# A change to a kernel

A Trainium2 kernel in Tile. Each change is traced through the code before it is run; then its result is given, and at the end why.

## The inputs

From the reference program:

~~~python
kernel_name = 'mk_metaformer_d2_conv_nchw128_e9d46f'
~~~

The reference program's inputs, by name, type and shape:

~~~text
x: float32 [4, 128, 64, 64]
L0_conv_Wq: float32 [128, 128]
L0_conv_bq: float32 [128]
L0_conv_Wk: float32 [128, 128]
L0_conv_bk: float32 [128]
L0_conv_Wv: float32 [128, 128]
L0_conv_bv: float32 [128]
L0_conv_Wo: float32 [128, 128]
L0_conv_bo: float32 [128]
L0_conv_off_dw_w: float32 [32, 1, 7, 7]
L0_conv_off_dw_b: float32 [32]
L0_conv_ln_w: float32 [32]
L0_conv_ln_b: float32 [32]
L0_conv_off_pw_w: float32 [2, 32]
L0_conv_rpe_w: float32 [128, 1, 3, 3]
L0_conv_rpe_b: float32 [128]
L0_ffn_W: float32 [128, 128]
L0_ffn_V: float32 [128, 128]
L0_ffn_gamma: float32 [128]
L0_ffn_beta: float32 [128]
L1_conv_W_in: float32 [8, 128, 512]
L1_conv_conv_w: float32 [8, 256, 4]
L1_conv_conv_b: float32 [8, 256]
L1_conv_W_xproj: float32 [8, 256, 40]
L1_conv_W_dt: float32 [8, 8, 256]
L1_conv_b_dt: float32 [8, 256]
L1_conv_A_log: float32 [8, 256, 16]
L1_conv_D_skip: float32 [8, 256]
L1_conv_W_out: float32 [8, 256, 128]
L1_conv_rms_w: float32 [8, 128]
L1_ffn_gate_w: float32 [64, 128]
L1_ffn_gate_b: float32 [64]
L1_ffn_weight1: float32 [64, 129, 512]
L1_ffn_weight2: float32 [64, 513, 128]
~~~

## The kernel

This version passes the check below. Parts that the changes do not touch are left out, as marked.

~~~python
from contextlib import ExitStack
import concourse.bass as bass
import concourse.tile as tile
from concourse import mybir
from concourse._compat import with_exitstack
from concourse.masks import make_identity
F32 = mybir.dt.float32
AF = mybir.ActivationFunctionType
ALU = mybir.AluOpType
AX = mybir.AxisListType
EXP_LN = "natural_log_exp_and_others"
EXP_TANH = "exp_and_others"
PSUM = bass.MemoryType.PSUM
DRAM = bass.MemoryType.DRAM
P = 128
B = 4
H = W = 64
L = H * W
G = 4
HD = P // G
K = 7
BLK = 512
ROWS = BLK // W
NBLK = L // BLK
TC = 16
KR, KC = ROWS + K - 1, TC + K - 1
NKEY = KR * KC
CH_ROWS = (5, 5, 4)
CHK = CH_ROWS[0] * KC
NPAD = len(CH_ROWS) * CHK
DEPTH = 8
NH = 2
DI = NH * P
NS = 16
RK = 8
DC = 4
TL = 512
NCK = L // TL
E = 64
HID = 512
NHC = HID // P
RT = 64
PRE = 512 + RT
V_BQ, V_BK, V_BV, V_BO, V_DWB, V_LNW, V_LNB, V_RPEB, V_GAMMA, V_BETA, V_GATEB, V_N = range(12)
class Ops:
    def __init__(self, nc, const):
        self.nc = nc
        self.ident = const.tile([P, P], F32, name="ident")
        make_identity(nc, self.ident)
        self.avg = const.tile([P, P], F32, name="avg")
        nc.vector.memset(self.avg, 1.0 / P)
        self.one = const.tile([P, 1], F32, name="one")
        nc.vector.memset(self.one, 1.0)
        self.eps5 = const.tile([P, 1], F32, name="eps5")
        nc.vector.memset(self.eps5, 1e-5)
        self.eps6 = const.tile([P, 1], F32, name="eps6")
        nc.vector.memset(self.eps6, 1e-6)
    def rstd(self, out, var, eps):
        self.nc.scalar.activation(out, var, AF.Ln, bias=eps)
        self.nc.scalar.activation(out, out, AF.Exp, scale=-0.5)
    def norm(self, out, x, n, avg, eps, work, psum, tag="mm"):
        nc = self.nc
        mean = psum.tile([P, n], F32, tag=tag, name="mean")
        nc.tensor.matmul(mean, avg, x, start=True, stop=True)
        xm = work.tile([P, n], F32, tag="xm", name="xm")
        nc.vector.tensor_tensor(xm, x, mean, ALU.subtract)
        sq = work.tile([P, n], F32, tag="sq", name="sq")
        nc.gpsimd.tensor_tensor(sq, xm, xm, ALU.mult)
        var = psum.tile([P, n], F32, tag=tag, name="var")
        nc.tensor.matmul(var, avg, sq, start=True, stop=True)
        r = work.tile([P, n], F32, tag="rstd", name="rstd")
        self.rstd(r, var, eps)
        shape = list(out.shape)
        if len(shape) == 3:
            xm = xm.rearrange("p (a b) -> p a b", a=shape[1])
            r = r.rearrange("p (a b) -> p a b", a=shape[1])
# ... lines 77 to 92 stand in the diff
        nc.sync.dma_start(out=proj, in_=I["proj"])
        wq, wk, wv, wo, wf = (proj[:, i, :] for i in range(5))
        dww = c.tile([P, K * K], F32, name="dww")
        nc.sync.dma_start(out=dww, in_=I["dw"])
        rpe = c.tile([P, 9], F32, name="rpe")
        nc.sync.dma_start(out=rpe, in_=I["rpe"])
        offw = c.tile([P, 2, P], F32, name="offw")
        nc.sync.dma_start(out=offw, in_=I["offw"])
        mask = c.tile([P, 9, NKEY], F32, name="mask")
        nc.sync.dma_start(out=mask, in_=I["mask"])
        def col(i):
            return vec[:, i : i + 1]
        gavg = c.tile([P, P], F32, name="gavg")
# ... lines 106 to 306 stand in the diff
        self.ops, self.wx_d, self.x1_d, self.x2_d = ops, wx_d, x1_d, x2_d
        c = ctx.enter_context(tc.tile_pool(name="rc", bufs=1))
        self.w = ctx.enter_context(tc.tile_pool(name="rw", bufs=2))
        self.ps = ctx.enter_context(tc.tile_pool(name="rps", bufs=1, space=PSUM))
        vt = self.vt = c.tile([P, P], F32, name="vt")
        nc.sync.dma_start(out=vt, in_=I["V"])
        vec = c.tile([P, V_N], F32, name="vec")
        nc.sync.dma_start(out=vec, in_=I["vec"])
        nc.vector.tensor_scalar(vt, vt, 0.5, None, ALU.mult)
        mv = c.tile([P, 2], F32, name="mv")
        nc.vector.bn_aggr(mv, stats.rearrange("p n s -> p (n s)"))
        sc = self.sc = c.tile([P, 1], F32, name="sc")
        ops.rstd(sc, mv[:, 1:2], ops.eps5)
        nc.scalar.preload_act_table_set(EXP_TANH)
        nc.vector.tensor_tensor(sc, sc, vec[:, V_GAMMA : V_GAMMA + 1], ALU.mult)
        sh = self.sh = c.tile([P, 1], F32, name="sh")
        nc.vector.tensor_tensor(sh, mv[:, 0:1], sc, ALU.mult)
        nc.vector.tensor_tensor(sh, vec[:, V_BETA : V_BETA + 1], sh, ALU.subtract)
        half = self.ps.tile([P, RT, B], F32, tag="p", name="half")
        nc.tensor.matmul(half[:, 0, 0:1], vt, ops.one, start=True, stop=True)
        nc.vector.tensor_tensor(sh, sh, half[:, 0, 0:1], ALU.add)
        z0 = c.tile([P, B], F32, name="z0")
        nc.vector.memset(z0, -1.0)
        self.before = z0
        self.got = {}
        self.load(0)
    def load(self, n):
        nc = self.nc
        here = (slice(None), slice(None), slice(n * RT, (n + 1) * RT))
        wx = self.w.tile([P, B, RT], F32, tag="wx", name="wx")
        nc.sync.dma_start(out=wx, in_=self.wx_d[here])
        x1 = self.w.tile([P, B, RT], F32, tag="x1", name="x1")
        nc.sync.dma_start(out=x1, in_=self.x1_d[here])
        nc.scalar.activation(wx, wx, AF.Identity, scale=self.sc, bias=self.sh)
        self.got[n] = wx, x1
    def step(self, t):
        nc = self.nc
        n, k = divmod(t, RT)
        if k == 0:
            self.wx, self.x1 = self.got.pop(n)
            self.p = self.ps.tile([P, RT, B], F32, tag="p", name="p")
            nc.tensor.matmul(
                self.p, self.ops.ident, self.wx.rearrange("p b t -> p t b"), start=True, stop=False,
                skip_group_check=True,
            )
            self.z = self.w.tile([P, RT, B], F32, tag="z", name="z")
        nc.tensor.matmul(
            self.p[:, k, :], self.vt, self.before, start=False, stop=True, skip_group_check=True
        )
        nc.scalar.activation(self.z[:, k, :], self.p[:, k, :], AF.Tanh, scale=0.5)
        self.before = self.z[:, k, :]
        if k == RT // 2 and n + 1 < L // RT:
            self.load(n + 1)
        if k == RT - 1:
            y = self.w.tile([P, RT, B], F32, tag="y", name="y")
            nc.gpsimd.tensor_scalar(y, self.z, 0.5, 0.5, ALU.mult, ALU.add)
            nc.gpsimd.tensor_tensor(self.x1, self.x1, y.rearrange("p t b -> p b t"), ALU.add)
            here = (slice(None), slice(None), slice(n * RT, (n + 1) * RT))
            nc.sync.dma_start(out=self.x2_d[here], in_=self.x1)
W_I, W_Z, W_X, W_DT = 0, DI, 2 * DI, 2 * DI + NH * P
W_OUT, W_GIVEN = 2 * DI + NH * P + P, 2 * DI + 2 * NH * P + P
class Body:
    def __init__(self, ck, l, b):
        self.ck, self.l, self.b = ck, l, b
        self.Cb, self.dA, self.dBx, self.hs = {}, {}, {}, {}
        self.v, self.dtxT, self.xD, self.dt, self.yTs, self.y = {}, {}, {}, {}, {}, {}
def mamba(tc, ops, I, rec, x2_d, x3_d):
    nc = tc.nc
    NSLOT = NS // 2 * NH
    NB = TL // P
    HQ = TL // 2
    SP = NS // 2
    SP_B = SP - 1
    with ExitStack() as ctx:
        c = ctx.enter_context(tc.tile_pool(name="mc", bufs=1))
        wp = ctx.enter_context(tc.tile_pool(name="mwp", bufs=2))
        w1 = ctx.enter_context(tc.tile_pool(name="mw1", bufs=1))
        w = ctx.enter_context(tc.tile_pool(name="mwk", bufs=2))
        w3 = ctx.enter_context(tc.tile_pool(name="mwk3", bufs=3))
        dap = ctx.enter_context(tc.tile_pool(name="mda", bufs=4))
# ... lines 387 to 415 left out
        def bank():
            return psf.tile([P, TL], F32, tag="f", name="f")
# ... lines 418 to 420 left out
        def blocks(ap):
# ... lines 422 to 429 left out
        def start_b(o):
            mean = bank()
            nc.tensor.matmul(mean, ops.avg, o.x2, start=True, stop=True)
            o.xm = w1.tile([P, TL], F32, tag="xm", name="xm")
# ... lines 434 to 442 left out
        def rstd(v, eps):
            r = w1.tile([P, TL], F32, tag="r", name="r")
            nc.scalar.activation(r, v, AF.Ln, bias=eps)
            nc.scalar.activation(v, r, AF.Exp, scale=-0.5)
        def edge(o):
            o.edge = w.tile([P, NH, DC - 1], F32, tag="edge", name="edge")
            part = w.tile([P, NH, DC - 1, DC - 1], F32, tag="part", name="part")
# ... lines 450 to 460 left out
        def proj(o, h):
# ... lines 462 to 466 left out
            at = W_I + h * P
# ... lines 468 to 471 left out
            for k in range(n):
                nc.scalar.activation(
                    o.xc[:, h, k : k + 1], v[:, k : k + 1], AF.Identity, scale=t,
                    bias=o.edge[:, h, k : k + 1],
                )
            nc.scalar.copy(tail[:, o.l, o.b, h, 0:n], v[:, TL - n :])
        def tap(o, h, k):
            x = o.xc[:, h, k:]
            nc.vector.scalar_tensor_tensor(
                x, o.v[h][:, : TL - k], taps[:, o.l, h, DC - 1 - k : DC - k], x, ALU.mult, ALU.add
            )
        def silu(o):
# ... lines 484 to 487 left out
            for h in range(NH):
                pz = bank()
                at = W_Z + h * P
# ... lines 491 to 499 left out
        def xproj(o):
            pd = bank()
            for h in range(NH):
                at = W_X + h * P
# ... lines 504 to 524 left out
        def step_proj(o):
            o.pt = [bank(), bank()]
            for h in range(NH):
                row = slice(h * 64, (h + 1) * 64)
# ... lines 529 to 537 left out
        def step_x(o):
            o.dtx = w1.tile([P, NH, TL], F32, tag="dtx", name="dtx")
            for h in range(NH):
                to = o.dtx[:, h, :].rearrange("p (n q t) -> p n q t", n=NB, q=2)
                nc.gpsimd.tensor_tensor(to, blocks(o.dt[h]), blocks(o.xc[:, h, :]), ALU.mult)
        def turn(o, h):
            o.dtxT[h] = w.tile([P, NB, P], F32, tag="dtxT", name="dtxT")
            p = bank()
            for n in range(NB):
                nc.tensor.transpose(
                    p[:, n * P : (n + 1) * P], o.dtx[:, h, n * P : (n + 1) * P], ops.ident
                )
            nc.scalar.copy(o.dtxT[h].rearrange("p n d -> p (n d)"), p)
# ... lines 551 to 664 left out
        def out_proj(o):
            po = bank()
            for h in range(NH):
                at = W_OUT + h * P
                nc.tensor.matmul(
                    po, o.given[:, at : at + P], o.y[h], start=h == 0, stop=h == NH - 1
                )
            o.sq = w1.tile([P, TL], F32, tag="sq", name="sq")
            nc.scalar.activation(o.sq, po, AF.Square)
            o.pos = w1.tile([P, TL], F32, tag="pos", name="pos")
            nc.scalar.activation(o.pos, po, AF.Copy, scale=rmsw[:, o.l : o.l + 1])
# ... lines 676 to 828 left out
def experts(tc, ops, I, x3_d, out):
    nc = tc.nc
    NT = L // P
    with ExitStack() as ctx:
        c = ctx.enter_context(tc.tile_pool(name="ec", bufs=1))
        big = ctx.enter_context(tc.tile_pool(name="eb", bufs=1))
        w = ctx.enter_context(tc.tile_pool(name="ew", bufs=2))
        wt = ctx.enter_context(tc.tile_pool(name="ewt", bufs=4))
        ps = ctx.enter_context(tc.tile_pool(name="eps", bufs=4, space=PSUM))
        ps_t = ctx.enter_context(tc.tile_pool(name="epst", bufs=2, space=PSUM))
# ... lines 839 to 848 left out
        for pr in range(B // 2):
            lg = big.tile([P, L], F32, tag="lg", name="lg")
            tok = [big.tile([P, NT, P], F32, tag=f"tok{i}", name="tok") for i in range(2)]
            for i in range(NBLK):
                pg = ps.tile([P, BLK], F32, tag="pg", name="pg", bufs=2)
                for k in range(2):
# ... lines 855 to 861 left out
                    pt = ps_t.tile([P, 4, P], F32, tag="pt", name="pt")
# ... lines 863 to 868 left out
            top = w.tile([P, 8], F32, tag="top", name="top")
# ... lines 870 to 872 left out
            tot = w.tile([P, 1], F32, tag="tot", name="tot")
# ... lines 874 to 881 left out
            pk = big.tile([P, NT, P], F32, tag="pk", name="pk")
            for q in range(NT // 4):
                pt = ps_t.tile([P, 4, P], F32, tag="pt", name="pt")
                for n in range(4):
                    o = (4 * q + n) * P
                    nc.tensor.transpose(pt[:, n, :], picks[pr][:, o : o + P], ops.ident)
                nc.scalar.copy(pk[:, 4 * q : 4 * q + 4, :], pt)
            for k in range(2):
                pp = ps.tile([P, E], F32, tag="mm", name="pp")
                for n in range(NT):
                    nc.tensor.matmul(
                        pp, tok[k][:, n, :], pk[:, n, k * E : (k + 1) * E],
# ... lines 894 to 896 left out
        ohT = c.tile([P, B, E], F32, name="ohT")
        NE = 16
        for q in range(E // NE):
            ph = ps.tile([P, NE, NHC, B], F32, tag="mm", name="ph")
            for n in range(NE):
                e = q * NE + n
                w1 = wt.tile([P, HID], F32, tag="w1", name="w1")
                nc.sync.dma_start(out=w1, in_=I["w1"][e, 0:P, :])
                for k in range(NHC):
                    nc.tensor.matmul(
                        ph[:, n, k, :], w1[:, k * P : (k + 1) * P], pooled[:, e, :],
                        start=True, stop=True,
                    )
            hid = w.tile([P, NE, NHC, B], F32, tag="hid", name="hid")
            for k in range(NHC):
                nc.vector.tensor_tensor(
                    hid[:, :, k, :],
                    ph[:, :, k, :],
                    b1[:, k, q * NE : (q + 1) * NE].unsqueeze(2).to_broadcast([P, NE, B]),
                    ALU.add,
                )
            nc.scalar.activation(hid, hid, AF.Gelu)
            po = ps.tile([P, NE, B], F32, tag="mm", name="po")
            for n in range(NE):
                e = q * NE + n
                w2 = wt.tile([P, NHC, P], F32, tag="w2", name="w2")
                nc.sync.dma_start(
                    out=w2, in_=I["w2"][e, 0:HID, :].rearrange("(k p) o -> p k o", p=P)
                )
                for k in range(NHC):
                    nc.tensor.matmul(
                        po[:, n, :], w2[:, k, :], hid[:, n, k, :],
                        start=k == 0, stop=k == NHC - 1,
                    )
            for b in range(B):
                nc.vector.tensor_tensor(
                    ohT[:, b, q * NE : (q + 1) * NE], po[:, :, b], b2[:, q * NE : (q + 1) * NE],
                    ALU.add,
                )
        for pr in range(B // 2):
            pt = ps_t.tile([P, 4, P], F32, tag="pt", name="pt")
            nc.tensor.transpose(
                pt[:, 0, :], ohT[:, 2 * pr : 2 * pr + 2, :].rearrange("p b e -> p (b e)"), ops.ident
            )
            for k in range(2):
                b = 2 * pr + k
                oh = w.tile([P, P], F32, tag="oh", name="oh")
                nc.vector.memset(oh, 0.0)
                nc.vector.tensor_copy(oh[k * E : (k + 1) * E, :], pt[k * E : (k + 1) * E, 0, :])
                for i in range(NBLK):
                    here = (slice(None), b, slice(i * BLK, (i + 1) * BLK))
                    po = ps.tile([P, BLK], F32, tag="mm", name="po")
                    nc.tensor.matmul(
                        po, oh, picks[pr][:, i * BLK : (i + 1) * BLK], start=True, stop=True
                    )
                    x3 = w.tile([P, BLK], F32, tag="x3", name="x3")
                    nc.sync.dma_start(out=x3, in_=x3_d[here])
                    nc.vector.tensor_tensor(x3, x3, po, ALU.add)
                    nc.sync.dma_start(out=out[here], in_=x3)
@with_exitstack
def tile_kernel(ctx: ExitStack, tc: tile.TileContext, I, out):
    nc = tc.nc
    const = ctx.enter_context(tc.tile_pool(name="const", bufs=1))
    dram = ctx.enter_context(tc.tile_pool(name="scratch", bufs=1, space=DRAM))
    nc.scalar.preload_act_table_set(EXP_LN)
    ops = Ops(nc, const)
    stats = const.tile([P, B * NBLK, 6], F32, name="stats")
    x1_d = dram.tile([P, B, L], F32, name="x1_d")
# ... lines 965 to 972 stand in the diff
def attention_masks():
    import numpy as np
    def seen(first, count, window, size):
        start = min(max(first - K // 2, 0), size - window)
        q = np.arange(first, first + count)
        k = np.arange(start, start + window)
        lo = np.clip(q - K // 2, 0, size - K)[:, None]
        return (k[None] >= lo) & (k[None] < lo + K)
    r = [seen(f, ROWS, KR, H) for f in (0, ROWS, H - ROWS)]
    c = [seen(f, TC, KC, W) for f in (0, TC, W - TC)]
    m = np.stack([np.einsum("ak,bl->abkl", x, y).reshape(P, NKEY) for x in r for y in c], axis=1)
    return np.where(m, np.float32(0), np.float32(-1e30)).astype(np.float32)
def layouts(a):
    import numpy as np
    def halves(v):
        return np.moveaxis(v.reshape(DEPTH, NH, P, *v.shape[2:]), 2, 0)
    f = {k: np.asarray(v) for k, v in a.items()}
    o = {}
    o["x"] = f["x"].reshape(B, P, L).transpose(1, 0, 2)
    o["proj"] = np.stack(
        [f[n].T for n in ("L0_conv_Wq", "L0_conv_Wk", "L0_conv_Wv", "L0_conv_Wo", "L0_ffn_W")],
        axis=1,
    )
    o["V"] = f["L0_ffn_V"].T
    vec = [f[f"L0_conv_b{n}"] for n in "qkvo"]
    vec += [np.tile(f[f"L0_conv_{n}"], G) for n in ("off_dw_b", "ln_w", "ln_b")]
    vec += [f["L0_conv_rpe_b"], f["L0_ffn_gamma"], f["L0_ffn_beta"], np.tile(f["L1_ffn_gate_b"], 2)]
    o["vec"] = np.stack(vec, axis=1)
    o["dw"] = np.tile(f["L0_conv_off_dw_w"].reshape(HD, K * K), (G, 1))
    o["rpe"] = f["L0_conv_rpe_w"].reshape(P, 9)
    offw = np.zeros((P, 2, P), np.float32)
    for g in range(G):
        ch = slice(g * HD, (g + 1) * HD)
        offw[ch, :, ch] = f["L0_conv_off_pw_w"].T[:, :, None]
    o["offw"] = offw
    o["mask"] = attention_masks()
# ... lines 1009 to 1013 left out
    for h in range(NH):
        ch = slice(h * P, (h + 1) * P)
        for at in (0, 64):
            to = W_X + h * P + at
            given[:, :, to : to + RK + 2 * NS] = f["L1_conv_W_xproj"][:, ch]
        given[:, :, W_OUT + h * P : W_OUT + (h + 1) * P] = f["L1_conv_W_out"][:, ch]
        given[:, h * 64 : h * 64 + RK, W_DT : W_DT + P] = f["L1_conv_W_dt"][:, :, ch]
# ... lines 1021 to 1030 left out
    o["w1"] = f["L1_ffn_weight1"]
# ... lines 1032 to 1035 left out
def kernel(**inputs):
# ... lines 1037 to 1039 left out
    arrays, I = {}, {}
    for name, a in layouts(inputs).items():
        arrays[f"in_{name}_dram"] = a
        I[name] = nc.dram_tensor(f"in_{name}_dram", a.shape, F32, kind="ExternalInput").ap()
    out = nc.dram_tensor("out_dram", (P, B, L), F32, kind="ExternalOutput").ap()
    with tile.TileContext(nc) as tc:
        tile_kernel(tc, I, out)
    r = run_bass_kernel_spmd(nc, [arrays], core_ids=[0])
    return r.results[0]["out_dram"].transpose(1, 0, 2).reshape(B, P, H, W)
~~~

## The check

Each version is built for the chip and then run in the instruction-level simulator with its race detector on. The run must end, and the outputs must be finite and agree with the reference within bounds. A version can fail by a data race, a semaphore race, a deadlock, NaN or inf, wrong values, a read of memory that it has not written, or a refusal by the build. The simulator fills memory that was never written with NaN and refuses most reads of bytes that still belong to an earlier tile. Tile gives a tile its slot at its first write; tiles of one tag take their slots in the order in which the code first writes them, while other ready work may be reordered; a deadlock over slots is found when the kernel is built.

## Change 1, to the kernel above

~~~diff
--- before.py
+++ after.py
@@ -77,16 +77,33 @@
         nc.gpsimd.tensor_tensor(out, xm, r, ALU.mult)
 def rows(ap, a=ROWS):
     return ap.rearrange("p (a b) -> p a b", a=a)
+CPLAN = """
+o.cen w.fetch |
+o.var o.rstd | o.norm
+| o.gelu o.off0 o.off1 q.cen
+o.tanh o.across0 | q.var q.rstd w.rpe0
+o.across1 v.cen | q.norm q.pq
+o.down q.q | v.var v.rstd w.rpe1 v.norm
+o.kv | v.pw
+v.wx | w.rpe2 w.wo w.x1 f.fetch
+""".strip("\n").split("\n")
+NSTEP = 8
+class Block:
+    def __init__(self, n):
+        self.b, self.i = divmod(n, NBLK)
+        self.r = self.i * ROWS
+        self.here = (slice(None), self.b, slice(self.i * BLK, (self.i + 1) * BLK))
 def conv_layer(tc, ops, I, x1_d, wx_d, stats):
     nc = tc.nc
     with ExitStack() as ctx:
         c = ctx.enter_context(tc.tile_pool(name="l0c", bufs=1))
-        big = ctx.enter_context(tc.tile_pool(name="l0big", bufs=1))
         w = ctx.enter_context(tc.tile_pool(name="l0w", bufs=2))
-        ps = ctx.enter_context(tc.tile_pool(name="l0ps", bufs=3, space=PSUM))
-        ps_l = ctx.enter_context(tc.tile_pool(name="l0psl", bufs=2, space=PSUM))
-        ps_t = ctx.enter_context(tc.tile_pool(name="l0pst", bufs=2, space=PSUM))
-        ps_a = ctx.enter_context(tc.tile_pool(name="l0psa", bufs=1, space=PSUM))
+        w1 = ctx.enter_context(tc.tile_pool(name="l0w1", bufs=1))
+        w4 = ctx.enter_context(tc.tile_pool(name="l0w4", bufs=4))
+        ps_f = ctx.enter_context(tc.tile_pool(name="l0pf", bufs=4, space=PSUM))
+        ps_l = ctx.enter_context(tc.tile_pool(name="l0pl", bufs=2, space=PSUM))
+        ps_a = ctx.enter_context(tc.tile_pool(name="l0pa", bufs=1, space=PSUM))
+        ps_c = ctx.enter_context(tc.tile_pool(name="l0pc", bufs=1, space=PSUM))
         vec = c.tile([P, V_N], F32, name="vec")
         nc.sync.dma_start(out=vec, in_=I["vec"])
         proj = c.tile([P, 5, P], F32, name="proj")
@@ -106,201 +123,345 @@
         nc.vector.memset(gavg, 0.0)
         for g in range(G):
             nc.vector.memset(gavg[g * HD : (g + 1) * HD, g * HD : (g + 1) * HD], 1.0 / HD)
+        cen = c.tile([P, P], F32, name="cen")
+        nc.vector.tensor_tensor(cen, ops.ident, ops.avg, ALU.subtract)
+        gcen = c.tile([P, P], F32, name="gcen")
+        nc.vector.tensor_tensor(gcen, ops.ident, gavg, ALU.subtract)
         rwo = c.tile([P, 9, P], F32, name="rwo")
         for t in range(9):
             nc.vector.tensor_scalar(rwo[:, t, :], wo, rpe[:, t : t + 1], None, ALU.mult)
-        exps = [c.tile([P, NPAD], F32, name=f"exps{i}") for i in range(6)]
-        for e in exps:
+        first = ps_f.tile([P, BLK], F32, tag="f", name="first")
+        nc.tensor.matmul(first[:, 0:1], wo, col(V_RPEB), start=True, stop=True)
+        bo = c.tile([P, 1], F32, name="bo")
+        nc.vector.tensor_tensor(bo, first[:, 0:1], col(V_BO), ALU.add)
+        scale = HD**-0.5
+        bq = c.tile([P, 1], F32, name="bq")
+        nc.vector.tensor_scalar(bq, col(V_BQ), scale, None, ALU.mult)
+        xn = c.tile([P, H + 1, W + 1], F32, name="xn")
+        nc.gpsimd.memset(xn[:, H, :], 0.0)
+        nc.gpsimd.memset(xn[:, 0:H, W : W + 1], 0.0)
+        qp = c.tile([P, H + 6, W + 6], F32, name="qp")
+        nc.gpsimd.memset(qp[:, 0:3, :], 0.0)
+        nc.gpsimd.memset(qp[:, H + 3 :, :], 0.0)
+        nc.gpsimd.memset(qp[:, 3 : H + 3, 0:3], 0.0)
+        nc.gpsimd.memset(qp[:, 3 : H + 3, W + 3 :], 0.0)
+        qt = c.tile([P, NBLK, W // TC, ROWS * TC], F32, name="qt")
+        kt = c.tile([P, H, W], F32, name="kt")
+        vt = c.tile([P, H, W], F32, name="vt")
+        exps = [c.tile([P, NPAD], F32, name=f"exps{i}") for i in range(4)]
+        wins = [c.tile([P, NPAD], F32, name=f"wins{i}") for i in range(2)]
+        for e in exps + wins:
             nc.vector.memset(e[:, NKEY:], 0.0)
-        n_exp = 0
-        scale = HD**-0.5
-        for b in range(B):
-            xn = big.tile([P, H + 1, W + 1], F32, tag="xn", name="xn")
-            nc.gpsimd.memset(xn[:, H, :], 0.0)
-            nc.gpsimd.memset(xn[:, 0:H, W : W + 1], 0.0)
-            qp = big.tile([P, H + 6, W + 6], F32, tag="qp", name="qp", bufs=2)
-            nc.gpsimd.memset(qp[:, 0:3, :], 0.0)
-            nc.gpsimd.memset(qp[:, H + 3 :, :], 0.0)
-            nc.gpsimd.memset(qp[:, 3 : H + 3, 0:3], 0.0)
-            nc.gpsimd.memset(qp[:, 3 : H + 3, W + 3 :], 0.0)
-            qt = big.tile([P, NBLK, W // TC, ROWS * TC], F32, tag="qt", name="qt")
-            kt = big.tile([P, H, W], F32, tag="kt", name="kt")
-            vt = big.tile([P, H, W], F32, tag="vt", name="vt")
-            for i in range(NBLK):
-                r = i * ROWS
-                xb = w.tile([P, BLK], F32, tag="xb", name="xb")
-                nc.sync.dma_start(out=xb, in_=I["x"][:, b, i * BLK : (i + 1) * BLK])
-                ops.norm(xn[:, r : r + ROWS, 0:W], xb, BLK, ops.avg, ops.eps6, w, ps)
-                pq = ps.tile([P, BLK], F32, tag="mm", name="pq")
-                nc.tensor.matmul(rows(pq), wq, xn[:, r : r + ROWS, 0:W], start=True, stop=True)
+        def bank(name):
+            return ps_f.tile([P, BLK], F32, tag="f", name=name)
+        def centre(o, x, by):
+            o.xm = bank("xm")
+            nc.tensor.matmul(o.xm, by, x, start=True, stop=True)
+            o.sq = w.tile([P, BLK], F32, tag="sq", name="sq")
+            nc.scalar.activation(o.sq, o.xm, AF.Square)
+        def variance(o, by):
+            o.vr = bank("vr")
+            nc.tensor.matmul(o.vr, by, o.sq, start=True, stop=True)
+        def rstd(o, eps):
+            o.rs = w.tile([P, BLK], F32, tag="rs", name="rs")
+            ops.rstd(o.rs, o.vr, eps)
+        def normed(out, o):
+            nc.vector.tensor_tensor(out, rows(o.xm), rows(o.rs), ALU.mult)
+        def fetch_x(o):
+            o.xb = w.tile([P, BLK], F32, tag="xb", name="xb")
+            nc.sync.dma_start(out=o.xb, in_=I["x"][o.here])
+        def q_proj(o):
+            o.pq = bank("pq")
+            nc.tensor.matmul(
+                rows(o.pq), wq, xn[:, o.r : o.r + ROWS, 0:W], start=True, stop=True
+            )
+        def q_out(o):
+            r = o.r + 3
+            nc.scalar.activation(
+                qp[:, r : r + ROWS, 3 : W + 3], rows(o.pq), AF.Identity, bias=col(V_BQ)
+            )
+            nc.scalar.activation(
+                qt[:, o.i].rearrange("p j (r c) -> p j r c", r=ROWS),
+                o.pq.rearrange("p (r j c) -> p j r c", r=ROWS, j=W // TC),
+                AF.Identity,
+                bias=bq,
+                scale=scale,
+            )
+        def tap(o, t):
+            dy, dx = divmod(t, K)
+            x = qp[:, o.r + dy : o.r + dy + ROWS, dx : dx + W]
+            if t == 0:
+                o.acc = ps_c.tile([P, BLK], F32, tag="acc", name="acc")
+                nc.vector.tensor_scalar(
+                    rows(o.acc), x, dww[:, 0:1], col(V_DWB), ALU.mult, ALU.add
+                )
+                return
+            to = o.acc
+            if t == K * K - 1:
+                to = o.off = w.tile([P, BLK], F32, tag="off", name="off")
+            nc.vector.scalar_tensor_tensor(
+                rows(to), x, dww[:, t : t + 1], rows(o.acc), ALU.mult, ALU.add
+            )
+        def gelu(o):
+            nc.scalar.activation(o.on, o.on, AF.Gelu, bias=col(V_LNB), scale=col(V_LNW))
+            nc.scalar.preload_act_table_set(EXP_LN)
+        def o_norm(o):
+            o.on = w1.tile([P, BLK], F32, tag="on", name="on")
+            normed(rows(o.on), o)
+        def offset(o, ax):
+            if ax == 0:
+                o.po = {}
+            o.po[ax] = bank("po")
+            nc.tensor.matmul(o.po[ax], offw[:, ax, :], o.on, start=True, stop=True)
+        def fractions(o):
+            o.f = []
+            for ax in range(2):
+                f = w1.tile([P, BLK], F32, tag=f"frac{ax}", name="f")
+                nc.scalar.activation(f, o.po[ax], AF.Tanh)
+                nc.gpsimd.tensor_scalar(f, f, 0.5, 0.5, ALU.mult, ALU.add)
+                o.f.append(rows(f))
+            nc.scalar.preload_act_table_set(EXP_LN)
+        def across(o, dy):
+            if dy == 0:
+                o.a = {}
+            left = xn[:, o.r + dy : o.r + dy + ROWS, 0:W]
+            right = xn[:, o.r + dy : o.r + dy + ROWS, 1 : W + 1]
+            o.a[dy] = w1.tile([P, BLK], F32, tag=f"a{dy}", name="a")
+            a = rows(o.a[dy])
+            nc.gpsimd.tensor_tensor(a, right, left, ALU.subtract)
+            nc.gpsimd.tensor_tensor(a, a, o.f[1], ALU.mult)
+            nc.gpsimd.tensor_tensor(a, a, left, ALU.add)
+        def down(o):
+            top, low = o.a[0], o.a[1]
+            nc.gpsimd.tensor_tensor(low, low, top, ALU.subtract)
+            nc.gpsimd.tensor_tensor(rows(low), rows(low), o.f[0], ALU.mult)
+            nc.gpsimd.tensor_tensor(top, top, low, ALU.add)
+        def keys_values(o):
+            for wt, bias, to in ((wk, V_BK, kt), (wv, V_BV, vt)):
+                pk = bank("pk")
+                nc.tensor.matmul(pk, wt, o.a[0], start=True, stop=True)
                 nc.scalar.activation(
-                    qp[:, r + 3 : r + 3 + ROWS, 3 : W + 3], rows(pq), AF.Identity, bias=col(V_BQ)
-                )
-                nc.vector.tensor_scalar(
-                    qt[:, i].rearrange("p j (r c) -> p j r c", r=ROWS),
-                    pq.rearrange("p (r j c) -> p j r c", r=ROWS, j=W // TC),
-                    col(V_BQ),
-                    None,
-                    ALU.add,
-                )
-            for i in range(NBLK):
-                r = i * ROWS
-                acc = w.tile([P, BLK], F32, tag="acc", name="acc")
-                nc.vector.tensor_scalar(
-                    rows(acc), qp[:, r : r + ROWS, 0:W], dww[:, 0:1], col(V_DWB), ALU.mult, ALU.add
-                )
-                for t in range(1, K * K):
-                    dy, dx = divmod(t, K)
-                    nc.vector.scalar_tensor_tensor(
-                        rows(acc),
-                        qp[:, r + dy : r + dy + ROWS, dx : dx + W],
-                        dww[:, t : t + 1],
-                        rows(acc),
-                        ALU.mult,
-                        ALU.add,
+                    to[:, o.r : o.r + ROWS, :], rows(pk), AF.Identity, bias=col(bias)
+                )
+        class Tile:
+            def __init__(self, n):
+                self.block, self.j = blocks[n // (W // TC)], n % (W // TC)
+                i, r, j = self.block.i, self.block.r, self.j
+                self.r0 = min(max(r - 3, 0), H - KR)
+                self.c0 = min(max(j * TC - 3, 0), W - KC)
+                self.m = 3 * (0 if i == 0 else 2 if i == NBLK - 1 else 1)
+                self.m += 0 if j == 0 else 2 if j == W // TC - 1 else 1
+                self.n = n
+                self.pl, self.lg, self.ex, self.pt, self.at = {}, {}, {}, {}, {}
+        def window(t):
+            t.win = wins[t.n % len(wins)]
+            nc.gpsimd.tensor_copy(
+                t.win[:, 0:NKEY].rearrange("p (a b) -> p a b", a=KR),
+                vt[:, t.r0 : t.r0 + KR, t.c0 : t.c0 + KC],
+            )
+        def turn_window(t):
+            pv = bank("pv")
+            t.vk = w.tile([P, 3, P], F32, tag="vk", name="vk")
+            for n in range(3):
+                nc.tensor.transpose(
+                    pv[:CHK, n * P : (n + 1) * P], t.win[:, n * CHK : (n + 1) * CHK], ops.ident
+                )
+            nc.scalar.copy(t.vk[:CHK].rearrange("p n c -> p (n c)"), pv[:CHK, 0 : 3 * P])
+        def logits(t, heads):
+            for g in heads:
+                ch = slice(g * HD, (g + 1) * HD)
+                t.pl[g] = ps_l.tile([P, BLK], F32, tag="pl", name="pl")
+                nc.tensor.matmul(
+                    t.pl[g][:, 0:NKEY].rearrange("p (a b) -> p a b", a=KR),
+                    qt[ch, t.block.i, t.j, :],
+                    kt[ch, t.r0 : t.r0 + KR, t.c0 : t.c0 + KC],
+                    start=True,
+                    stop=True,
+                )
+        def masked(t, g):
+            if g == 0:
+                t.top = w.tile([P, G], F32, tag="top", name="top", bufs=3)
+                t.tot = w.tile([P, G], F32, tag="tot", name="tot", bufs=3)
+            lg = t.lg[g] = w4.tile([P, NKEY], F32, tag="lg", name="lg")
+            nc.vector.tensor_tensor(lg, t.pl[g][:, 0:NKEY], mask[:, t.m, :], ALU.add)
+            nc.vector.tensor_reduce(t.top[:, g : g + 1], lg, AX.X, ALU.max, negate=True)
+        def exp(t, g):
+            t.ex[g] = exps[g]
+            nc.scalar.activation(
+                t.ex[g][:, 0:NKEY],
+                t.lg[g],
+                AF.Exp,
+                bias=t.top[:, g : g + 1],
+                accum_out=t.tot[:, g : g + 1],
+            )
+        def turn(t, g):
+            t.pt[g] = bank("pt")
+            for n in range(3):
+                nc.tensor.transpose(
+                    t.pt[g][:CHK, n * P : (n + 1) * P],
+                    t.ex[g][:, n * CHK : (n + 1) * CHK],
+                    ops.ident,
+                )
+        def keep(t, g):
+            t.at[g] = w.tile([P, 3, P], F32, tag=f"at{g}", name="at")
+            nc.scalar.copy(t.at[g][:CHK].rearrange("p n c -> p (n c)"), t.pt[g][:CHK, 0 : 3 * P])
+        def share(t):
+            nc.vector.reciprocal(t.tot, t.tot)
+            t.rx = w.tile([P, G, HD], F32, tag="rx", name="rx")
+            nc.gpsimd.tensor_copy(t.rx, t.tot.unsqueeze(2).to_broadcast([P, G, HD]))
+        def values(t):
+            t.pa = ps_a.tile([P, 4, P], F32, tag="pa", name="pa")
+            for n in range(3):
+                for g in range(G):
+                    ch = slice(g * HD, (g + 1) * HD)
+                    nc.tensor.matmul(
+                        t.pa[ch, 0, :],
+                        t.vk[:CHK, n, ch],
+                        t.at[g][:CHK, n, :],
+                        start=n == 0,
+                        stop=n == 2,
+                        skip_group_check=True,
                     )
-                on = w.tile([P, BLK], F32, tag="on", name="on")
-                ops.norm(on, acc, BLK, gavg, ops.eps6, w, ps)
-                nc.scalar.activation(on, on, AF.Gelu, bias=col(V_LNB), scale=col(V_LNW))
-                frac = []
-                for ax in range(2):
-                    po = ps.tile([P, BLK], F32, tag="mm", name="po")
-                    nc.tensor.matmul(po, offw[:, ax, :], on, start=True, stop=True)
-                    f = w.tile([P, BLK], F32, tag=f"frac{ax}", name="f")
-                    nc.scalar.activation(f, po, AF.Tanh)
-                    nc.gpsimd.tensor_scalar(f, f, 0.5, 0.5, ALU.mult, ALU.add)
-                    frac.append(rows(f))
-                fy, fx = frac
-                lerp = []
-                for dy, eng in ((0, nc.gpsimd), (1, nc.vector)):
-                    left = xn[:, r + dy : r + dy + ROWS, 0:W]
-                    right = xn[:, r + dy : r + dy + ROWS, 1 : W + 1]
-                    t = w.tile([P, BLK], F32, tag=f"lerp{dy}", name="t")
-                    eng.tensor_tensor(rows(t), right, left, ALU.subtract)
-                    eng.tensor_tensor(rows(t), rows(t), fx, ALU.mult)
-                    eng.tensor_tensor(rows(t), rows(t), left, ALU.add)
-                    lerp.append(t)
-                top, low = lerp
-                nc.vector.tensor_tensor(low, low, top, ALU.subtract)
-                nc.gpsimd.tensor_tensor(rows(low), rows(low), fy, ALU.mult)
-                nc.gpsimd.tensor_tensor(top, top, low, ALU.add)
-                for wt, bias, to in ((wk, V_BK, kt), (wv, V_BV, vt)):
-                    pk = ps.tile([P, BLK], F32, tag="mm", name="pk")
-                    nc.tensor.matmul(pk, wt, top, start=True, stop=True)
-                    nc.scalar.activation(
-                        to[:, r : r + ROWS, :], rows(pk), AF.Identity, bias=col(bias)
-                    )
-            for i in range(NBLK):
-                r = i * ROWS
-                r0 = min(max(r - 3, 0), H - KR)
-                sblk = w.tile([P, ROWS, W], F32, tag="sblk", name="sblk")
-                for j in range(W // TC):
-                    c0 = min(max(j * TC - 3, 0), W - KC)
-                    m = 3 * (0 if i == 0 else 2 if i == NBLK - 1 else 1)
-                    m += 0 if j == 0 else 2 if j == W // TC - 1 else 1
-                    vw = w.tile([P, KR, KC], F32, tag="vw", name="vw")
-                    nc.gpsimd.tensor_copy(vw, vt[:, r0 : r0 + KR, c0 : c0 + KC])
-                    vw = vw.rearrange("p a b -> p (a b)")
-                    pv = ps_t.tile([P, 3, P], F32, tag="tr", name="pv")
-                    vk = w.tile([P, 3, P], F32, tag="vk", name="vk")
-                    for n, nr in enumerate(CH_ROWS):
-                        o = n * CHK
-                        nc.tensor.transpose(
-                            pv[: nr * KC, n, :], vw[:, o : o + nr * KC], ops.ident
-                        )
-                    nc.scalar.copy(vk[:CHK, 0:2, :], pv[:CHK, 0:2, :])
-                    last = CH_ROWS[2] * KC
-                    nc.scalar.copy(vk[:last, 2, :], pv[:last, 2, :])
-                    top = w.tile([P, G], F32, tag="top", name="top", bufs=3)
-                    tot = w.tile([P, G], F32, tag="tot", name="tot", bufs=3)
-                    pa = ps_a.tile([P, P], F32, tag="pa", name="pa")
-                    for g in range(G):
-                        ch = slice(g * HD, (g + 1) * HD)
-                        pl = ps_l.tile([P, NKEY], F32, tag="pl", name="pl")
-                        nc.tensor.matmul(
-                            pl.rearrange("p (a b) -> p a b", a=KR),
-                            qt[ch, i, j, :],
-                            kt[ch, r0 : r0 + KR, c0 : c0 + KC],
-                            start=True,
-                            stop=True,
-                        )
-                        lg = w.tile([P, NKEY], F32, tag="lg", name="lg")
-                        nc.vector.tensor_tensor(lg, pl, mask[:, m, :], ALU.add)
-                        nc.vector.tensor_reduce(
-                            top[:, g : g + 1], lg, AX.X, ALU.max, negate=True
-                        )
-                        nc.gpsimd.tensor_scalar(
-                            top[:, g : g + 1], top[:, g : g + 1], scale, None, ALU.mult
-                        )
-                        ex = exps[n_exp % len(exps)]
-                        n_exp += 1
-                        nc.scalar.activation(
-                            ex[:, 0:NKEY],
-                            lg,
-                            AF.Exp,
-                            bias=top[:, g : g + 1],
-                            scale=scale,
-                            accum_out=tot[:, g : g + 1],
-                        )
-                        pt = ps_t.tile([P, 3, P], F32, tag="tr", name="pt")
-                        for n in range(3):
-                            nc.tensor.transpose(
-                                pt[:CHK, n, :], ex[:, n * CHK : (n + 1) * CHK], ops.ident
-                            )
-                        at = w.tile([P, 3, P], F32, tag="at", name="at")
-                        nc.scalar.copy(at[:CHK], pt[:CHK])
-                        for n, nr in enumerate(CH_ROWS):
-                            nc.tensor.matmul(
-                                pa[:, ch],
-                                at[: nr * KC, n, :],
-                                vk[: nr * KC, n, ch],
-                                start=n == 0,
-                                stop=n == 2,
-                            )
-                    nc.vector.reciprocal(tot, tot)
-                    att = w.tile([P, P], F32, tag="att", name="att")
-                    nc.vector.tensor_tensor(
-                        att.rearrange("p (g d) -> p g d", g=G),
-                        pa.rearrange("p (g d) -> p g d", g=G),
-                        tot.unsqueeze(2).to_broadcast([P, G, HD]),
-                        ALU.mult,
-                    )
-                    pt = ps_t.tile([P, 3, P], F32, tag="tr", name="pt")
-                    nc.tensor.transpose(pt[:, 0, :], att, ops.ident)
-                    nc.vector.tensor_scalar(
-                        sblk[:, :, j * TC : (j + 1) * TC],
-                        pt[:, 0, :].rearrange("p (a b) -> p a b", a=ROWS),
-                        col(V_RPEB),
-                        None,
-                        ALU.add,
-                    )
-                po = ps.tile([P, BLK], F32, tag="mm", name="po")
+            nc.tensor.transpose(t.pa[:, 1, :], t.rx.rearrange("p g d -> p (g d)"), ops.ident)
+        def shares(t):
+            t.ts = w.tile([P, P], F32, tag="ts", name="ts")
+            nc.scalar.copy(t.ts, t.pa[:, 1, :])
+        def weighed(t):
+            o = t.block
+            if t.j == 0:
+                o.sblk = w.tile([P, ROWS, W], F32, tag="sblk", name="sblk")
+            nc.vector.tensor_tensor(
+                o.sblk[:, :, t.j * TC : (t.j + 1) * TC],
+                rows(t.pa[:, 0, :]),
+                rows(t.ts),
+                ALU.mult,
+            )
+        def encode(o, k):
+            if k == 0:
+                o.pe = bank("po")
+            for t in range(3 * k, 3 * k + 3):
+                dy, dx = divmod(t, 3)
                 nc.tensor.matmul(
-                    po, wo, sblk.rearrange("p a b -> p (a b)"), start=True, stop=False
-                )
-                for t in range(9):
-                    dy, dx = divmod(t, 3)
-                    nc.tensor.matmul(
-                        rows(po),
-                        rwo[:, t, :],
-                        qp[:, r + 2 + dy : r + 2 + dy + ROWS, 2 + dx : 2 + dx + W],
-                        start=False,
-                        stop=t == 8,
-                    )
-                here = (slice(None), b, slice(i * BLK, (i + 1) * BLK))
-                xr = w.tile([P, BLK], F32, tag="xb", name="xr")
-                nc.sync.dma_start(out=xr, in_=I["x"][here])
-                x1 = w.tile([P, BLK], F32, tag="x1", name="x1")
-                nc.vector.scalar_tensor_tensor(x1, po, col(V_BO), xr, ALU.add, ALU.add)
-                nc.sync.dma_start(out=x1_d[here], in_=x1)
-                tn = w.tile([P, BLK], F32, tag="on", name="tn")
-                ops.norm(tn, x1, BLK, ops.avg, ops.eps5, w, ps)
-                pw = ps.tile([P, BLK], F32, tag="mm", name="pw")
-                nc.tensor.matmul(pw, wf, tn, start=True, stop=True)
-                wx = w.tile([P, BLK], F32, tag="wx", name="wx")
-                nc.scalar.copy(wx, pw)
-                nc.vector.bn_stats(stats[:, b * NBLK + i, :], wx)
-                nc.sync.dma_start(out=wx_d[here], in_=wx)
+                    rows(o.pe),
+                    rwo[:, t, :],
+                    qp[:, o.r + 2 + dy : o.r + 2 + dy + ROWS, 2 + dx : 2 + dx + W],
+                    start=t == 0,
+                    stop=False,
+                )
+        def out_proj(o):
+            nc.tensor.matmul(
+                o.pe, wo, o.sblk.rearrange("p a b -> p (a b)"), start=False, stop=True
+            )
+        def fetch_again(o):
+            o.xr = w.tile([P, BLK], F32, tag="xr", name="xr")
+            nc.sync.dma_start(out=o.xr, in_=I["x"][o.here])
+        def residual(o):
+            o.x1 = w.tile([P, BLK], F32, tag="x1", name="x1")
+            nc.vector.scalar_tensor_tensor(o.x1, o.pe, bo, o.xr, ALU.add, ALU.add)
+            nc.sync.dma_start(out=x1_d[o.here], in_=o.x1)
+        def v_norm(o):
+            o.tn = w1.tile([P, BLK], F32, tag="tn", name="tn")
+            normed(rows(o.tn), o)
+        def w_proj(o):
+            o.pw = bank("pw")
+            nc.tensor.matmul(o.pw, wf, o.tn, start=True, stop=True)
+        def w_out(o):
+            wx = w.tile([P, BLK], F32, tag="wx", name="wx")
+            nc.scalar.copy(wx, o.pw)
+            nc.vector.bn_stats(stats[:, o.b * NBLK + o.i, :], wx)
+            nc.sync.dma_start(out=wx_d[o.here], in_=wx)
+        pieces = {
+            "f.fetch": fetch_x,
+            "q.cen": lambda o: centre(o, o.xb, cen),
+            "q.var": lambda o: variance(o, ops.avg),
+            "q.rstd": lambda o: rstd(o, ops.eps6),
+            "q.norm": lambda o: normed(xn[:, o.r : o.r + ROWS, 0:W], o),
+            "q.pq": q_proj,
+            "q.q": q_out,
+            "o.cen": lambda o: centre(o, o.off, gcen),
+            "o.var": lambda o: variance(o, gavg),
+            "o.rstd": lambda o: rstd(o, ops.eps6),
+            "o.norm": o_norm,
+            "o.gelu": gelu,
+            "o.off0": lambda o: offset(o, 0),
+            "o.off1": lambda o: offset(o, 1),
+            "o.tanh": fractions,
+            "o.across0": lambda o: across(o, 0),
+            "o.across1": lambda o: across(o, 1),
+            "o.down": down,
+            "o.kv": keys_values,
+            "w.rpe0": lambda o: encode(o, 0),
+            "w.rpe1": lambda o: encode(o, 1),
+            "w.rpe2": lambda o: encode(o, 2),
+            "w.wo": out_proj,
+            "w.fetch": fetch_again,
+            "w.x1": residual,
+            "v.cen": lambda o: centre(o, o.x1, cen),
+            "v.var": lambda o: variance(o, ops.avg),
+            "v.rstd": lambda o: rstd(o, ops.eps5),
+            "v.norm": v_norm,
+            "v.pw": w_proj,
+            "v.wx": w_out,
+        }
+        plan = [[part.split() for part in row.split("|")] for row in CPLAN]
+        NB = B * NBLK
+        blocks = [Block(n) for n in range(NB)]
+        tiles = [Tile(n) for n in range(NB * (W // TC))]
+        def block(n):
+            return blocks[n] if 0 <= n < NB else None
+        def pair(p):
+            if not 0 <= p < NB * NSTEP:
+                return None
+            t, h = divmod(p, 2)
+            return tiles[t], (2 * h, 2 * h + 1)
+        def tile_at(n):
+            return tiles[n] if 0 <= n < len(tiles) else None
+        ATT = 3
+        fetch_x(blocks[0])
+        for i in range(-2, NB + ATT + 2):
+            who = {"q": block(i + 2), "o": block(i - 1), "w": block(i - 4), "v": block(i - 5)}
+            who["f"] = block(i + 3)
+            n_tap = 0
+            def do(what):
+                if who[what[0]]:
+                    pieces[what](who[what[0]])
+            for s in range(NSTEP):
+                p = NSTEP * (i - ATT) + s
+                old = tile_at(p // 2 - 1) if p % 2 else None
+                if old:
+                    values(old)
+                if p % 2 == 0:
+                    if tile_at(p // 2 - 2):
+                        weighed(tile_at(p // 2 - 2))
+                    if tile_at(p // 2 - 1):
+                        share(tile_at(p // 2 - 1))
+                    if tile_at(p // 2):
+                        window(tile_at(p // 2))
+                now, was, then = pair(p), pair(p - 1), pair(p + 1)
+                if was:
+                    for g in was[1]:
+                        turn(was[0], g)
+                if p % 2 and tile_at(p // 2):
+                    turn_window(tile_at(p // 2))
+                for k in range(2):
+                    if now:
+                        masked(now[0], now[1][k])
+                        exp(now[0], now[1][k])
+                    if was:
+                        keep(was[0], was[1][k])
+                if old:
+                    shares(old)
+                end = -(-(s + 1) * K * K // NSTEP)
+                for what in plan[s][0]:
+                    do(what)
+                if then:
+                    logits(*then)
+                if block(i):
+                    while n_tap < end:
+                        tap(blocks[i], n_tap)
+                        n_tap += 1
+                for what in plan[s][1]:
+                    do(what)
 class Recurrence:
     def __init__(self, ctx, tc, ops, I, stats, wx_d, x1_d, x2_d):
         nc = self.nc = tc.nc
@@ -965,8 +1126,8 @@
     x2_d = dram.tile([P, B, L], F32, name="x2_d")
     x3_d = dram.tile([P, B, L], F32, name="x3_d")
     wx_d = dram.tile([P, B, L], F32, name="wx_d")
-    conv_layer(tc, ops, I, x1_d, wx_d, stats)
     with tc.manual_schedule(), ExitStack() as c:
+        conv_layer(tc, ops, I, x1_d, wx_d, stats)
         rec = Recurrence(c, tc, ops, I, stats, wx_d, x1_d, x2_d)
         mamba(tc, ops, I, rec, x2_d, x3_d)
     experts(tc, ops, I, x3_d, out)
~~~

### Trace

1. The hunks, in the diff's order.
- `CPLAN`, `NSTEP = 8` and `Block` are new. The pools become `l0pf` (4 banks, tag `f`), `l0pl` (2), `l0pa` (1) and `l0pc` (1).
- `cen`, `gcen`, `bo`, a scaled `bq`, and single `xn`, `qp`, `qt`, `kt`, `vt`, `exps`, `wins` are placed in `c`.
- The straight loops become pieces run by a pipelined loop over `i` and `s`. All general PSUM work of these pieces goes through `bank()`.
- `conv_layer` moves under `tc.manual_schedule()`.

2. PSUM size: 4 + 2 + 1 + 1 = 8 banks of 2 KiB per partition, the full PSUM of the Trainium skill's PSUM page. Each `f` tile is 512 fp32, one bank. The build has room.

3. Do the single `qp`, `xn`, `kt` and `vt` hold the right rows? Block n gets `q` at i = n-2, taps at n, `o` at n+1 and attention at p = 8(i-3)+s, so i = n+3.
- Taps of block 0 at i=0 read `qp` rows 0..13. Block 1 was written at i=-1.
- `across` dy=1 of block 0 at i=1 reads `xn` row 8, from block 1 at i=-1. The last block of an image reads row 64, zeroed at setup.
- `logits` of tile 0 run at i=2, s=7 and read `kt` rows 0..13. `o.kv` for block 1 runs at i=2, s=6, just before.
- Block 8 of the next image writes `kt` rows 0..7 at i=9, while block 7 reads rows 50..63. `qp` rows 3..10 are rewritten at i=6, while `encode` of block 1 finished at i=5.
These reads find the bytes meant for them.

4. Are the new operands legal? `tap` has `x` in SBUF and, after the first, `o.acc` in PSUM, so at most one PSUM tensor input, with an fp32 PSUM output for all but the last, which writes `o.off` in SBUF. `normed` and `weighed` each have one PSUM input. The GpSimd calls in `across`, `down`, `window` and `share` touch only SBUF tiles. No operand breaks the PSUM rule.

5. Does `start=n == 0` in `values` spoil a neighbouring group? `t.pa[ch, 0, :]` covers exactly 32 partitions for each g. A first matmul clears bits over the bank on the quadrants it writes, as the Trainium skill's PSUM page states, so the four groups are independent. The transpose into `pa[:, 1, :]` follows all n=2 matmuls. The groups close cleanly.

6. Padding: NKEY = 14·22 = 308 and NPAD = 3·110 = 330. Columns 308..329 of `exps` and `wins` are zeroed by `nc.vector.memset(e[:, NKEY:], 0.0)`. Transposes of 110 columns read written bytes.

7. Rotating tags other than `f`. `pl` has 2 slots: a pair is written at s and read by `masked` at s+1, before the next `logits`. `pa` has 1: tile m is written at p=2m+3, read by `shares` there and `weighed` at 2m+4, before `values` at 2m+5. `vk` is written at 2m+1 and read at 2m+3, with 2 slots. These fit.

8. Tag `f`, live tiles in a steady iteration, say i=8. s=0: `turn` makes two `pt`, both released by `keep`; then `o.cen` makes `xm`, live until `o.norm` at s=1. s=1: `xm` + two `pt` + `pv` = 4, exactly full. `pv` is released by `nc.scalar.copy(t.vk...)`, the `pt` tiles by `keep`, and `o.var` then fits.

9. s=2: two `pt` come and go. The right part runs `o.off0`, `o.off1` and `q.cen`: `po[0]`, `po[1]` and `xm` are live, three of four. The readers of `po` are in `fractions` (`o.tanh`, left part of s=3). The last reader of `xm` is `q.norm` at s=4.

10. s=3: what comes first in code order? p is odd, so `for g in was[1]: turn(was[0], g)` comes before everything that frees a bank. The first `pt` takes the fourth slot. The second `pt` needs a fifth. Could a slot be freed?
- `po[0]` and `po[1]` are released by `nc.scalar.activation(f, o.po[ax], AF.Tanh)`, written after the `masked`/`exp`/`keep` loop.
- `xm` goes at s=4.
- The first `pt` is released by `keep`, which on ScalarE is written after `turn_window`'s `nc.scalar.copy(t.vk...)`.
- That copy reads `pv`, whose transposes stand on TensorE behind the second `turn`.

11. The cycle: TensorE's second `turn` waits for a slot; ScalarE's `keep` and tanh stand behind the `vk` copy; that copy waits for `pv`, behind the second `turn`. In code order on both engines, nothing moves. The skill's PSUM page says the ScalarE queue is strict FIFO, so the chip will not pass the blocked copy.

12. Could the scheduler reorder and break it? Free to reorder, it could put tanh or the first `keep` ahead of the copy. The change, however, puts `conv_layer` inside `tc.manual_schedule()`, and the rows of `CPLAN` lay out an issue order by hand. Its implementation is not printed; the name and use point to code order being kept. That is the uncertain link.

13. Is s=3 the only place? s=5: `pe` (s=3 to s=7), `xm` of `v.cen` (s=4) and `pq` (s=4, read by `q.q` at s=5 left) are live, then two `pt` and `pv`: six wanted. s=7: `pe`, `pw`, two `pt`, `pv`: five, and `pv` finds no slot while the copy that reads it precedes `keep` and `v.wx`. The same cycle follows.

14. When is it first met? At i=3, s=1, `turn` begins; `was` is tile 0. At i=3, s=3, `o` is block 2 and `q` is block 5, so step 10's three banks are live. The fault does not depend on data.

15. Weighing: image boundaries, operands, padding and accumulation groups close. The demand on tag `f` exceeds four banks at s=3, 5 and 7 with releases behind the waiters. The forecast is a slot deadlock found while building, with doubt only over how strictly the manual schedule keeps code order.

Verdict before the run: it deadlocks (chance of passing: 27 in 100).

### Result

The version deadlocked.

~~~text
DeadlockException: Deadlock detected!
Tile pt_621 (needed by I-622, InstMatmult from kernel.py::300) is waiting for a slot of tag 'f' of pool 'l0pf' (bufs=4); all of that tag's slots are held by po_595, po_597, pt_617, xm_599.
If the tiles on a line above must be live at the same time, raise bufs= for their tag or give some of them another tag.
  line 1206, in kernel: with tile.TileContext(nc) as tc:
~~~

## Trying a fix

Steps 10 and 11 hold: po_595 and po_597 are the `o.off` banks, xm_599 is `q.cen`'s, pt_617 the first `turn`, and pt_621 the second. Each head's `keep` must precede the next `turn`, and `turn_window` must follow both, which also cures steps 5 and 7.

~~~diff
--- before.py
+++ after.py
@@ -439,10 +439,7 @@
                         window(tile_at(p // 2))
                 now, was, then = pair(p), pair(p - 1), pair(p + 1)
-                if was:
-                    for g in was[1]:
-                        turn(was[0], g)
-                if p % 2 and tile_at(p // 2):
-                    turn_window(tile_at(p // 2))
                 for k in range(2):
+                    if was:
+                        turn(was[0], was[1][k])
                     if now:
                         masked(now[0], now[1][k])
@@ -450,4 +447,6 @@
                     if was:
                         keep(was[0], was[1][k])
+                if p % 2 and tile_at(p // 2):
+                    turn_window(tile_at(p // 2))
                 if old:
                     shares(old)
~~~

Longer-lived `f` tiles entering the steps number at most three, at s=3 and s=5. One `pt` or `pv` at a time makes four, and every release then stands earlier in code order. `exp` writes the other pair of `exps`, and `vk` is still filled before `values` two steps later, so no operand changes. The remaining risk is a fault further on in the new pipeline or at the move into the manual schedule, never reached so far. Chance of passing: 85 in 100.

The patched version passed the check.

The pass confirms the cure: every release now precedes its waiter. "must precede the next `turn`" overstates: once `turn_window` follows the loop, `keep` no longer waits for the second `turn`, and interleaving leaves each engine's order unchanged. "steps 5 and 7" should read s=5 and s=7. The manual schedule, "never reached so far", already enclosed the deadlock. Only the early `t.vk` copy is given up; the patched version was not run on a chip.

## Why change 1 failed

The deciding rule is that tiles of one tag take its slots in code order, and that, where each engine keeps code order, the release whose slot a waiting tile takes must not stand, on its own engine, behind an instruction that needs the waiting tile or a later one. The message and the code give it.

Before the change `pv` and `pt` had the pool `l0pst` to themselves, apart from the `mm` tiles that live longer. Each was copied out right after its transposes, and `conv_layer` stood outside `tc.manual_schedule()`.

On a chip. The build stops while the instructions are being ordered, so no program exists and nothing reaches a chip.

The trace in hindsight. The forecast was right, and steps 10 and 11 decided it. The result supports step 12's doubtful link: the body of `manual_schedule` is not printed, yet the tanh that would free two banks was not moved ahead. The build stopped before step 13's further places, s=5 and s=7, could show. The patched version makes as many tiles there, but each `keep` now precedes the copy into `t.vk`, and no more than four are live at once in code order.

To carry over. When hand-ordered pieces share one PSUM tag, count the live tiles at each step, and where the count exceeds `bufs` check that, for each further tile, the release whose slot it takes does not stand, on its own engine, behind an instruction that needs that tile or a later one of the tag.
